# Packing the expert result table by unit number and remapping the positions used to read it back, in the routed FFN phase

A Trainium2 kernel in raw Bass, reviewed for correctness before it was run.

## The reference

~~~python
import numpy as np
import jax
import jax.numpy as jnp
def _softmax(x, axis=-1):
    return jax.nn.softmax(x, axis=axis)
def _gelu(x):
    return jax.nn.gelu(x, approximate=True)
def _silu(x):
    return jax.nn.silu(x)
def _sigmoid(x):
    return jax.nn.sigmoid(x)
def _layernorm(x, axis=-1, eps=1e-05):
    m = jnp.mean(x, axis=axis, keepdims=True)
    v = jnp.var(x, axis=axis, keepdims=True)
    return (x - m) / jnp.sqrt(v + eps)
def _scatter_add(tgt, idx, src, axis=0):
    return tgt.at[idx].add(src)
def _segment_sum(src, seg, n):
    return jax.ops.segment_sum(src, seg, n)
kernel_name = 'mk_flamingo_gated_d1_seqx_r2_c6c78f'
def setup_inputs(seed: int=0):
    np.random.seed(seed)
    _w = jnp.asarray
    def _rec_inputs():
        import jax
        import jax.numpy as jnp
        _rk = jax.random.key(seed)
        x = -0.0002928 + 1 * jax.random.normal(jax.random.fold_in(_rk, 1), (8, 512, 512), jnp.float32)
        _lenS = 512 - jax.random.randint(jax.random.fold_in(_rk, 7), (8,), 0, max(1, 512 // 4) + 1, jnp.int32)
        _lenS2 = 512 - jax.random.randint(jax.random.fold_in(_rk, 8), (8,), 0, max(1, 512 // 4) + 1, jnp.int32)
        _ctx_1024P = jax.random.normal(jax.random.fold_in(_rk, 11), (8, 16, 512), jnp.float32)
        _ctx_1024c = jax.random.dirichlet(jax.random.fold_in(_rk, 511), 0.3 * jnp.ones((16,), jnp.float32), (8, 512))
        _ctx_1024t = jnp.einsum('bsk,bkd->bsd', _ctx_1024c, _ctx_1024P)
        _ctx_1024t = _ctx_1024t * jax.lax.rsqrt(jnp.mean(jnp.square(_ctx_1024t)) + 1e-12) * 0.953939
        ctx_1024 = -1.52775e-05 + 0.999936 * (_ctx_1024t + 0.3 * jax.random.normal(jax.random.fold_in(_rk, 611), (8, 512, 512), jnp.float32))
        _g = jax.random.normal(jax.random.fold_in(_rk, 9001), (2, 1), jnp.float32)
        _g = jnp.sign(_g) * jnp.maximum(jnp.abs(_g), 1.0) + (_g == 0) * 1.0
        g_xattn = _g[0]
        g_ffn = _g[1]
        return (x, ctx_1024, g_xattn, g_ffn)
    x, ctx_1024, g_xattn, g_ffn = _rec_inputs()
    def _L0_xattn_setup():
        import jax, jax.numpy as jnp
        import numpy as np
        DIM = 512
        NUM_HEADS = 8
        HEAD_DIM = 64
        INNER = NUM_HEADS * HEAD_DIM
        key = jax.random.key(seed)
        ks = jax.random.split(key, 7)
        B, N, M = (8, 256, 2048)
        x = jax.random.normal(ks[0], (B, N, DIM), dtype=jnp.float32)
        context = jax.random.normal(ks[1], (B, M, DIM), dtype=jnp.float32)
        s_in = 1.0 / np.sqrt(DIM)
        s_inner = 1.0 / np.sqrt(INNER)
        Wq = jax.random.normal(ks[2], (DIM, INNER), dtype=jnp.float32) * s_in
        Wk = jax.random.normal(ks[3], (DIM, INNER), dtype=jnp.float32) * s_in
        Wv = jax.random.normal(ks[4], (DIM, INNER), dtype=jnp.float32) * s_in
        Wo = jax.random.normal(ks[5], (INNER, DIM), dtype=jnp.float32) * s_inner
        bo = jax.random.normal(ks[6], (DIM,), dtype=jnp.float32) * 0.01
        return {'x': x, 'context': context, 'Wq': Wq, 'Wk': Wk, 'Wv': Wv, 'Wo': Wo, 'bo': bo}
    _L0_xattn_all = _L0_xattn_setup()
    _L0_xattn_in = {k: v for k, v in _L0_xattn_all.items() if k in ('Wq', 'Wk', 'Wv', 'Wo', 'bo')}
    del _L0_xattn_all
    def _L0_ffn_setup():
        import jax, jax.numpy as jnp
        import numpy as np
        B, N, D, E, R, K = (4, 1024, 512, 8, 128, 2)
        key = jax.random.key(seed)
        ks = jax.random.split(key, 5)
        scale = 0.02
        return {'x': jax.random.normal(ks[0], (B, N, D), dtype=jnp.float32), 'gate_w': jax.random.normal(ks[1], (D, E), dtype=jnp.float32) * scale, 'Wu': jax.random.normal(ks[2], (E, D, R), dtype=jnp.float32) * scale, 'Wv': jax.random.normal(ks[3], (E, D, R), dtype=jnp.float32) * scale, 'Wo': jax.random.normal(ks[4], (E, R, D), dtype=jnp.float32) * scale}
    _L0_ffn_all = _L0_ffn_setup()
    _L0_ffn_in = {k: v for k, v in _L0_ffn_all.items() if k in ('gate_w', 'Wu', 'Wv', 'Wo')}
    del _L0_ffn_all
    return {'x': x, 'ctx_1024': ctx_1024, 'g_xattn': g_xattn, 'g_ffn': g_ffn, 'L0_xattn_Wq': _L0_xattn_in['Wq'], 'L0_xattn_Wk': _L0_xattn_in['Wk'], 'L0_xattn_Wv': _L0_xattn_in['Wv'], 'L0_xattn_Wo': _L0_xattn_in['Wo'], 'L0_xattn_bo': _L0_xattn_in['bo'], 'L0_ffn_gate_w': _L0_ffn_in['gate_w'], 'L0_ffn_Wu': _L0_ffn_in['Wu'], 'L0_ffn_Wv': _L0_ffn_in['Wv'], 'L0_ffn_Wo': _L0_ffn_in['Wo']}
def reference(x, ctx_1024, g_xattn, g_ffn, L0_xattn_Wq, L0_xattn_Wk, L0_xattn_Wv, L0_xattn_Wo, L0_xattn_bo, L0_ffn_gate_w, L0_ffn_Wu, L0_ffn_Wv, L0_ffn_Wo):
    import jax
    import jax.numpy as jnp
    def _L0_xattn_ref(x, context, Wq, Wk, Wv, Wo, bo):
        import jax, jax.numpy as jnp
        import numpy as np
        DIM = 512
        NUM_HEADS = 8
        HEAD_DIM = 64
        INNER = NUM_HEADS * HEAD_DIM
        B, N, _ = x.shape
        M = context.shape[1]
        scale = HEAD_DIM ** (-0.5)
        q = (x @ Wq).reshape(B, N, NUM_HEADS, HEAD_DIM).transpose(0, 2, 1, 3)
        k = (context @ Wk).reshape(B, M, NUM_HEADS, HEAD_DIM).transpose(0, 2, 1, 3)
        v = (context @ Wv).reshape(B, M, NUM_HEADS, HEAD_DIM).transpose(0, 2, 1, 3)
        attn = jax.nn.softmax(jnp.einsum('bhnd,bhmd->bhnm', q, k) * scale, axis=-1)
        out = jnp.einsum('bhnm,bhmd->bhnd', attn, v)
        out = out.transpose(0, 2, 1, 3).reshape(B, N, INNER)
        return out @ Wo + bo
    def _L0_ffn_ref(x, gate_w, Wu, Wv, Wo):
        import jax, jax.numpy as jnp
        import numpy as np
        B, N, D, E, R, K = (4, 1024, 512, 8, 128, 2)
        logits = jnp.einsum('bnd,de->bne', x, gate_w)
        topv, topi = jax.lax.top_k(logits, K)
        w = jax.nn.softmax(topv, axis=-1)
        u = jnp.einsum('bnd,edr->bner', x, Wu)
        v = jnp.einsum('bnd,edr->bner', x, Wv)
        s = jax.nn.silu(u) * v
        Y = jnp.einsum('bner,erd->bned', s, Wo)
        y_sel = jnp.take_along_axis(Y, topi[..., None], axis=2)
        out = jnp.einsum('bnkd,bnk->bnd', y_sel, w)
        return out
    x = x + jnp.tanh(g_xattn[0]) * _L0_xattn_ref(_layernorm(x, axis=-1), ctx_1024, L0_xattn_Wq, L0_xattn_Wk, L0_xattn_Wv, L0_xattn_Wo, L0_xattn_bo)
    x = x + jnp.tanh(g_ffn[0]) * _L0_ffn_ref(_layernorm(x, axis=-1), L0_ffn_gate_w, L0_ffn_Wu, L0_ffn_Wv, L0_ffn_Wo)
    return x
_drawn_inputs = setup_inputs
def setup_inputs(seed=0):
    import zlib
    import numpy as np
    out = dict(_drawn_inputs(seed))
    spreads = {}
    factors = {'L0_xattn_bo': 7.786,
     'L0_ffn_gate_w': 4.291,
     'L0_ffn_Wu': 3.765,
     'L0_ffn_Wv': 3.693,
     'L0_ffn_Wo': 3.691}
    for name, (base, spread) in spreads.items():
        noise = np.random.default_rng([zlib.crc32(name.encode()), seed]).standard_normal(out[name].shape)
        drawn = base * np.exp(spread * noise) if base else spread * noise
        out[name] = jnp.asarray(drawn.astype(out[name].dtype))
    for name, factor in factors.items():
        out[name] = (out[name] * factor).astype(out[name].dtype)
    return out
~~~

## The kernel before

This version passed the check below.

Parts that the change does not touch are left out, as marked.

~~~python
import concourse.bass as bass
from concourse import mybir
from contextlib import ExitStack
F32 = mybir.dt.float32
F16 = mybir.dt.float16
I32 = mybir.dt.int32
U32 = mybir.dt.uint32
ALU = mybir.AluOpType
ACT = mybir.ActivationFunctionType
AXX = mybir.AxisListType.X
P = 128
XS = 16.0
WS = 256.0
EPS = 1e-5
LN_CHAIN = 6
class Count:
    def __init__(self, value=0):
        self.set(value, value)
    def set(self, value, parity):
        self.value, self.parity = value, parity
    def take(self, n=1):
        now, self.bank = self.value, self.parity % 2
# ... lines 23 to 27 left out
LN_CONSTANTS = (0.25, -0.5, XS)
# ... lines 29 to 43 left out
def attention_phase(nc, x, ctx_in, g1, wq, wk, wv, wo, bo, x2_dram, ident, ln_cst):
    B, S, D = x.shape
    HD = 64
    KC = D // P
    TT = S // P
    PAIRS = D // P
    HB = 2 * PAIRS
    SC2 = XS * XS
    SHIFT = 44.0
    QS = 1.0 / WS
# ... lines 54 to 56 left out
    PRE_UNITS = 2 * TT + TT + 4
    BATCH_UNITS = 2 * 8 + 2 * 6
    MX_UNITS = 2 * TT + 1
    PRE_HI, BATCH_HI = 2 * TT + TT + 4, 24
    ctx = ExitStack()
    with ctx:
        sb = lambda name, shape, dt=F32: ctx.enter_context(nc.sbuf_tensor(name, shape, dt))
        ps = lambda name, shape, dt=F32: ctx.enter_context(nc.psum_tensor(name, shape, dt))
        sem = lambda name: ctx.enter_context(nc.semaphore(name))
        W = {n: (sb(f"w{n}_hi", [P, KC, D], F16), sb(f"w{n}_lo", [P, KC, D], F16)) for n in "qkvo"}
# ... lines 67 to 73 left out
        V = sb("V", [P, 2, TT, HB, 2 * HD + 1], F16)
# ... lines 75 to 77 left out
        O = [sb(f"O{r}", [P, TT, D]) for r in range(2)]
# ... lines 79 to 93 left out
        ST = ps("ST", [P, 2, S])
        MX = ps("MX", [P, 2, S])
        PV = ps("PV", [P, 2, 4, P])
        G = ps("G", [P, 2, S])
# ... lines 98 to 132 left out
        QK_DMAS = 12
# ... lines 134 to 152 left out
        def _(sp):
# ... lines 154 to 175 left out
            for t in range(TT):
                load_tile(0, t)
                if t == 0:
                    sp.dma_start(stage["q"][:], wq.rearrange("(c p) n -> p c n", p=P)).then_inc(w_ld["q"], 16)
                    sp.dma_start(stage["k"][:], wk.rearrange("(c p) n -> p c n", p=P)).then_inc(w_ld["k"], 16)
                    sp.dma_start(stage["v"][:], wv.rearrange("(c p) n -> p c n", p=P)).then_inc(w_ld["v"], 16)
            sp.dma_start(bo_b[:], bo.rearrange("(a n) -> a n", a=1).to_broadcast([P, D])).then_inc(const_ld, 16)
            sp.dma_start(gate[:, 0:1], g1.rearrange("(a n) -> a n", a=1).to_broadcast([P, 1])).then_inc(const_ld, 16)
            sp.wait_ge(w_ready, 1)
            sp.dma_start(stage["o"][:], wo.rearrange("(c p) n -> p c n", p=P)).then_inc(w_ld["o"], 16)
# ... lines 186 to 229 left out
        def _(pool):
# ... lines 231 to 234 left out
            def factors(b):
                pool.wait_ge(stats_ready, (b + 1) * TT)
                layernorm_factors(nc.gpsimd, link, stats, work, ln_cst, rs[:], nb[:], D).then_inc(ln_ready, 1)
            factors(0)
            pool.wait_ge(xn_ready, TT)
            factors(1)
            pool.wait_ge(tanh_done, 1)
            nc.gpsimd.tensor_scalar(tgbo[:], bo_b[:], gate[:, 1:2], None, ALU.mult).then_inc(tgbo_ready, 1)
            pool.wait_ge(tgbo_ready, 1)
            def step(b, j, r=0):
                known = isinstance(b, int)
                if not known or b > 0:
                    k = j % 2
                    pool.wait_ge(xr_ld[k], (b * 2 - 1 + j // 2) * 16)
                    since(pool, x2_st[k], (b * 2 - 1 + j // 2) * 16)
                    nc.gpsimd.tensor_tensor(xb[:, k, :], xr[:, k, :], tgbo[:], ALU.add).then_inc(xb_ready, 1)
                for hh in range(2):
                    hd = b * HB + 2 * j + hh
# ... lines 253 to 259 left out
            for j in range(4):
                k = j % 2
                pool.wait_ge(xr_ld[k], (B * 2 - 1 + j // 2) * 16)
                pool.wait_ge(x2_st[k], (B * 2 - 1 + j // 2) * 16)
                nc.gpsimd.tensor_tensor(xb[:, k, :], xr[:, k, :], tgbo[:], ALU.add).then_inc(xb_ready, 1)
        @block.scalar
        def _(act):
# ... lines 267 to 356 left out
        def _(dve):
# ... lines 358 to 363 left out
            def lo_part(dst, hi_view, scale):
# ... lines 365 to 369 left out
                nc.vector.scalar_tensor_tensor(out=dst, in0=src, scalar=scale, in1=hi_view,
                                               op0=ALU.mult, op1=ALU.subtract).then_inc(evacuated, 1)
            def statistics(t, use):
                dve.wait_ge(x_ld[t], use * 16)
# ... lines 374 to 378 left out
            def negate(n):
                dve.wait_ge(mx_taken, n)
                nc.vector.tensor_scalar(mneg[:], mx[:].rearrange("p h t -> p (h t)"), -1.0 / SC2, SHIFT,
                                        ALU.mult, ALU.add).then_inc(mneg_ready, 1)
            def max_rows(n, odd):
                dve.wait_ge(mx_filled, n + 1)
# ... lines 385 to 389 left out
            def v_lo(t, r):
                u = unit.take()
                dve.wait_ge(hi_done, hi.take() + 1)
                nc.vector.scalar_tensor_tensor(
                    out=V[:, r, t, :, HD + 1:], in0=G[:, unit.bank, :].rearrange("p (h d) -> p h d", d=HD), scalar=QS,
                    in1=V[:, r, t, :, 0:HD], op0=ALU.mult, op1=ALU.subtract).then_inc(evacuated, 1)
            def head_out(hd, j, hh, r):
                dve.wait_ge(pv_done, hd + 1)
                link(nc.vector.reciprocal(rec[:, hh, :], PV[:, hh, :, HD:HD + 1].rearrange("p t o -> p (t o)")))
                h = 2 * j + hh
                nc.vector.tensor_tensor(O[r][:, :, h * HD:(h + 1) * HD], PV[:, hh, :, 0:HD],
                                        rec[:, hh, :].unsqueeze(2).to_broadcast([P, TT, HD]),
                                        ALU.mult).then_inc(o_ready, 1)
            def probs_lo(hd, hh, c):
                dve.wait_ge(ph_ready, hd * 4 + c + 1)
                nc.vector.tensor_tensor(Pl[:, hh, c, :], P32[:, c, :], Ph[:, hh, c, :],
                                        ALU.subtract).then_inc(pl_vec, 1)
            def x2_rows(w, j, uses):
# ... lines 408 to 411 left out
                nc.vector.scalar_tensor_tensor(out=x2t[:, j % 2, :], in0=G[:, unit.bank, :], scalar=gate[:, 2:3],
                                               in1=xb[:, j % 2, :], op0=ALU.mult, op1=ALU.add).then_inc(evacuated, 1)
            def weight_lo(n, k):
                dve.wait_ge(w_hi, k + 1)
                nc.vector.scalar_tensor_tensor(out=W[n][1][:].rearrange("p c n -> p (c n)"),
                                               in0=stage[n][:].rearrange("p c n -> p (c n)"), scalar=WS,
                                               in1=W[n][0][:].rearrange("p c n -> p (c n)"),
                                               op0=ALU.mult, op1=ALU.subtract).then_inc(w_ready, 1)
            for t in range(TT):
                statistics(t, 1)
# ... lines 422 to 434 left out
            dve.wait_ge(tanh_done, 1)
            nc.vector.tensor_scalar(gate[:, 2:3], gate[:, 1:2], 1.0 / (XS * WS), None, ALU.mult).then_inc(gate_ready, 1)
            dve.wait_ge(gate_ready, 1)
            for t in range(TT):
# ... lines 439 to 503 left out
        def _(pe):
# ... lines 505 to 596 left out
            def step(b, j, r=0):
# ... lines 598 to 603 left out
                s, use = slot_and_use(b, j + 1)
                qk_r = r if j < 2 else nr
                def maxima(*ks):
                    for k in ks:
# ... lines 608 to 611 left out
                def side(t):
                    if j < 2:
                        x_tile(t, b * 4 + 4 + t)
                        c_tile(t, b + 2)
                    else:
                        u, g = bank()
                        product(g, v_parts(t, nr)).then_inc(filled, 1)
                def last_head(*ts):
                    for t in ts:
                        if w or j:
                            weighted(hd - 1, (2 * j - 1) % HB, r if j else nr, t)
                for k in range(4):
                    n = "qk"[k // 2]
# ... lines 625 to 665 left out
def ffn_phase(nc, x2_dram, g2, gate_w, wu, wv, wo, out, ident, ln_cst):
    B, S, D = x2_dram.shape
    E, _, R = wu.shape
    KC = D // P
    TT = S // P
    K = 2
    ROWS = B * S
    UNITS = ROWS * K // S + E - 1
    LISTED = UNITS + 2
    SPARE = LISTED - ROWS * K // S
    BLOCKS = E * B + SPARE
    TK = TT * K
    x2_d = x2_dram.rearrange("b (t p) d -> b p t d", p=P)
    out_d = out.rearrange("b (t p) d -> b p t d", p=P)
    xn_dram = nc.dram_tensor("xn_scratch", (ROWS, D), F32, kind="Internal").ap()
    xn_d = xn_dram.rearrange("(b t p) d -> b p t d", t=TT, p=P)
    ids_dram = nc.dram_tensor("row_number_table", (BLOCKS * S, 1), U32, kind="Internal").ap()
    ids_d = ids_dram.rearrange("(s p k) o -> s p (k o)", p=P, k=TT)
    y_dram = nc.dram_tensor("result_table", (BLOCKS * S, D), F32, kind="Internal").ap()
    y_d = y_dram.rearrange("(s p k) d -> s p k d", p=P, k=TT)
    ctx = ExitStack()
    with ctx:
        sb = lambda name, shape, dt=F32: ctx.enter_context(nc.sbuf_tensor(name, shape, dt))
        ps = lambda name, shape, dt=F32: ctx.enter_context(nc.psum_tensor(name, shape, dt))
        sem = lambda name: ctx.enter_context(nc.semaphore(name))
        stage = {n: sb(f"f{n}_stage", [P, E, D]) for n in "uvo"}
        g_stage = sb("gate_w_stage", [P, KC, E])
        W = {n: (sb(f"f{n}_hi", [P, E, D], F16), sb(f"f{n}_lo", [P, E, D], F16)) for n in "uvo"}
        Wg = (sb("fg_hi", [P, KC, E], F16), sb("fg_lo", [P, KC, E], F16))
        halves = lambda z: z[:].rearrange("p (r t) d -> p r t d", r=2)
        xg, y_sb, res = halves(stage["u"]), halves(stage["v"]), halves(stage["v"])
        yg = (stage["o"], stage["u"])
        x2s = sb("x2s", [P, B, TT, D])
        xn = sb("xn2", [P, 2, TT, D])
        xT = (sb("x2T_hi", [P, 2, KC, S], F16), sb("x2T_lo", [P, 2, KC, S], F16))
        th = sb("th", [P, S])
        s32 = sb("s32", [P, S])
        sT = (sb("sT_hi", [P, S], F16), sb("sT_lo", [P, S], F16))
# ... lines 704 to 709 left out
        took = sb("took", [P, 1])
        idx = sb("idx", [P, TT, 8], U32)
        idf = sb("idf", [P, TT, K])
        gap = sb("gap", [P, TT])
        gexp = sb("gexp", [P, TT])
        den = sb("den", [P, TT])
        w12 = sb("w12", [P, TT, K])
        w_all = sb("w_all", [P, B, TK])
        chosen = sb("chosen", [P, TT, K, E])
        both = sb("both", [P, TT, E], F16)
        rank = sb("rank", [P, TT, E])
        place = sb("place", [P, TT, K, E])
        pos_f = sb("pos_f", [P, TK])
        pos_st = sb("pos_staged", [P, 2, TK], U32)
        tok_st = sb("row_numbers_staged", [P, 2, TT], U32)
        pos_all = sb("pos_all", [P, B, TK], U32)
        tokid = sb("tokid", [P, B * TT], U32)
        base = sb("base", [P, E])
        start0 = sb("start0", [P, E])
        tri = sb("tri", [P, P], F16)
        ones = sb("ones", [P, P], F16)
        tri32 = sb("tri32", [P, P])
        ones32 = sb("ones32", [P, P])
        iota = sb("iota", [P, E])
        thr = sb("thr", [P, B])
        unit_no = sb("unit_no", [P, LISTED])
        cmp = sb("cmp", [P, E, B])
        nt = sb("nt", [P, E])
        cum = sb("cum", [P, 4, E])
        ucmp = sb("ucmp", [P, LISTED, E])
        ucmp2 = sb("ucmp2", [P, LISTED, E])
        ue = sb("ue", [P, LISTED])
        uw = sb("uw", [P, 2, LISTED])
        unit_expert = sb("unit_expert", [P, LISTED], U32)
        unit_block = sb("unit_block", [P, LISTED], U32)
        zeros = sb("zeros", [P, BLOCKS * S // P], U32)
        idt = sb("unit_row_numbers", [P, 2, TT], U32)
        junk = sb("junk", [P, 1])
        gate = sb("gate2", [P, 3])
        U = ps("U", [P, S])
        Vp = ps("Vp", [P, S])
        M = ps("M", [P, 2, S])
        Y = ps("Y", [P, TT, D])
        L, RK = U, Vp
        g_ld = sem("gate_w_loaded")
        w_ld = [sem(f"expert{e}_loaded") for e in range(E)]
        const_ld = sem("f_constants_loaded")
        consts = sem("f_constants_written")
        tanh_done, gate_ready = sem("f_tanh_done"), sem("f_gate_ready")
        w_hi, w_ready = sem("f_weight_hi"), sem("f_weights_ready")
        x_ld = [sem(f"x2_loaded{r}") for r in range(2)]
        xn_st = [sem(f"xn_stored{r}") for r in range(2)]
        zero_st = sem("table_cleared")
        chain, pool_chain, held = sem("f_vector_chain"), sem("f_pool_chain"), sem("pool_held")
        stats_ready, ln_ready, xn_ready = sem("f_stats_ready"), sem("f_ln_ready"), sem("f_xn_ready")
        m_filled, t_hi, m_free = sem("transposes_filled"), sem("xT_hi_written"), sem("transposes_taken")
        l_filled, l_free = sem("logits_filled"), sem("logits_taken")
        gap_ready, exp_ready = sem("logit_gap_ready"), sem("gap_exp_ready")
        both_ready, rk_filled, pos_ready = sem("choices_ready"), sem("ranks_filled"), sem("places_ready")
        scattered = [sem(f"row_numbers_scattered{r}") for r in range(2)]
        table_ready = sem("unit_table_ready")
        idt_ld = [sem(f"unit_rows_loaded{r}") for r in range(2)]
        xg_ld = [sem(f"rows_gathered{r}") for r in range(2)]
        u_filled, v_filled = sem("u_filled"), sem("v_filled")
        tanh_ready, a_done, s_done = sem("tanh_ready"), sem("u_bank_free"), sem("v_bank_free")
        s_hi, s_lo = sem("sT_hi_written"), sem("sT_lo_written")
        y_filled, y_taken = sem("y_tiles_done"), sem("y_tiles_taken")
        y_st = [sem(f"y_stored{r}") for r in range(2)]
        yg_ld = [sem(f"results_gathered{r}") for r in range(2)]
        half_done, out_ready = sem("first_results_added"), sem("out_ready")
# ... lines 780 to 786 left out
                group(i * 2 + 1, 1, i)
            group(B - 2, 0, B // 2 - 1)
            group(B - 1, 1, B // 2 - 1)
        def units(eng, unit):
            unit(0, 0, 0)
            unit(1, 1, 0)
            with eng.Fori(1, (UNITS - 1) // 2) as i:
                unit(i * 2, 0, i)
                unit(i * 2 + 1, 1, i)
            for s in range((UNITS - 1) // 2 * 2, UNITS):
                unit(s, s % 2, s // 2)
        known = lambda v: isinstance(v, int)
        @block.sync
        def _(sp):
            for f in range(2):
                sp.dma_start(x2s[:, f], x2_d[f]).then_inc(x_ld[f], 16)
            sp.dma_start(g_stage[:], gate_w.rearrange("(c p) e -> p c e", p=P)).then_inc(g_ld, 16)
            sp.dma_start(gate[:, 0:1], g2.rearrange("(a n) -> a n", a=1).to_broadcast([P, 1])).then_inc(const_ld, 16)
            for r in range(2):
                sp.sem_inc(y_st[r], 16)
            sp.wait_ge(consts, 1)
            sp.dma_start(ids_dram.rearrange("(p k) o -> p (k o)", p=P), zeros[:]).then_inc(zero_st, 16)
            def group(f, r, half):
                sp.wait_ge(xn_ready, f + 1)
                sp.dma_start(xn_d[f], xn[:, r]).then_inc(xn_st[r], 16)
                if not known(f) or f < B - 2:
                    sp.dma_start(x2s[:, f + 2],
                                 x2_d[f + 2]).then_inc(x_ld[r], 16)
                if known(f) and f < 2:
                    for e in range(f * E // 2, (f + 1) * E // 2):
                        for n, w in (("u", wu), ("v", wv)):
                            sp.dma_start(stage[n][:, e, :].rearrange("p (c r) -> p c r", c=KC),
                                         w[e].rearrange("(c p) r -> p c r", p=P)).then_inc(w_ld[e], 16)
                        sp.dma_start(stage["o"][:, e, :], wo[e]).then_inc(w_ld[e], 16)
            groups(sp, group)
            def row_numbers(s, r, use=0):
                o = sp.value_load(unit_block[0:1, s:s + 1] if known(s) else unit_block[0:1, bass.ds(s, 1)],
                                  min_val=0, max_val=BLOCKS - 1)
                since(sp, xg_ld[r], use * (TT * 16))
                sp.dma_start(idt[:, r], ids_d[o]).then_inc(idt_ld[r], 16)
            def store(s, r):
                o = sp.value_load(unit_block[0:1, s:s + 1] if known(s) else unit_block[0:1, bass.ds(s, 1)],
                                  min_val=0, max_val=BLOCKS - 1)
                sp.wait_ge(y_taken, s * TT + TT)
                sp.dma_start(y_d[o], y_sb[:, r]).then_inc(y_st[r], 16)
            for r in range(2):
                sp.wait_ge(scattered[r], B // 2 * TK * 16)
            sp.wait_ge(table_ready, 2)
            row_numbers(0, 0)
            row_numbers(1, 1)
            def unit(s, r, half):
                if not known(s) or s < UNITS - 2:
                    row_numbers(s + 2, r, half + 1)
                if not known(s) or s > 0:
                    store(s - 1, 1 - r)
            units(sp, unit)
            store(UNITS - 1, (UNITS - 1) % 2)
            def result(f, r, half):
                sp.wait_ge(out_ready, f + 1)
                sp.dma_start(out_d[f], res[:, r]).then_inc(st[r], 16)
            groups(sp, result)
            for r in range(2):
                sp.wait_ge(st[r], B // 2 * 16)
        @block.gpsimd
        def _(pool):
            links = Count(0)
# ... lines 853 to 855 left out
            def hold(n):
                since(pool, held, n)
                nc.gpsimd.tensor_tensor(junk[:], ones32[:, 0:1], ones32[:, 0:1], ALU.mult).then_inc(held, 1)
            def factors(f, r):
                links.set(f * LN_CHAIN, 0)
                pool.wait_ge(stats_ready, f + 1)
                layernorm_factors(nc.gpsimd, link, stats[:, r], work[:, r], ln_cst, rs[:, r], nb[:, r], D).then_inc(ln_ready, 1)
            def scatter(f, r):
                pool.wait_ge(pos_ready, f + 1)
                hold(f)
                for j in range(TK):
                    nc.gpsimd.indirect_dma_start(ids_dram, bass.IndirectOffsetOnAxis(pos_st[:, r, j:j + 1], 0),
                                                 tok_st[:, r, j // K:j // K + 1], None).then_inc(scattered[r], 16)
            nc.gpsimd.iota(iota[:], [[1, E]], base=0, channel_multiplier=0,
                           allow_small_or_imprecise_dtypes=True)
            nc.gpsimd.iota(start0[:], [[ROWS, E]], base=0, channel_multiplier=0,
                           allow_small_or_imprecise_dtypes=True)
            nc.gpsimd.iota(thr[:], [[S, B]], base=0, channel_multiplier=0,
                           allow_small_or_imprecise_dtypes=True)
            nc.gpsimd.iota(unit_no[:], [[1, LISTED]], base=0, channel_multiplier=0,
                           allow_small_or_imprecise_dtypes=True)
            nc.gpsimd.iota(tokid[:], [[P, B * TT]], base=0, channel_multiplier=1)
            nc.gpsimd.memset(zeros[:], 0).then_inc(consts, 1)
            nc.gpsimd.memset(ones32[:], 1.0).then_inc(consts, 1)
            pool.wait_ge(consts, 2)
            nc.gpsimd.affine_select(out=tri32[:], in_=ones32[:], compare_op=ALU.is_gt, fill=0.0, base=0,
                                    pattern=[[1, P]], channel_multiplier=-1).then_inc(consts, 1)
            factors(0, 0)
            factors(1, 1)
            pool.wait_ge(zero_st, 16)
            def group(f, r, half):
                if not known(f) or f < B - 2:
                    factors(f + 2, r)
                if not known(f) or f > 0:
                    scatter(f - 1, 1 - r)
            groups(pool, group)
            scatter(B - 1, 1)
            def gather(s, r, half):
                pool.wait_ge(idt_ld[r], half * 16 + 16)
                since(pool, m_filled, (s + (B - 1)) * KC)
                hold(s + B)
                for t in range(TT):
                    nc.gpsimd.indirect_dma_start(xg[:, r, t, :], None, xn_dram,
                                                 bass.IndirectOffsetOnAxis(idt[:, r, t:t + 1], 0)).then_inc(xg_ld[r], 16)
            for r in range(2):
                pool.wait_ge(xn_st[r], B // 2 * 16)
            pool.wait_ge(w_ready, 1 + 3 * E)
            units(pool, gather)
            def pair(f, r, half):
                links.set(B * LN_CHAIN + f if known(f) else f + B * LN_CHAIN, 0)
                since(pool, yg_ld[r], half * (TK * 16))
                link(nc.gpsimd.tensor_copy(pos_st[:, r], pos_all[:, f]))
                since(pool, out_ready, f - 1)
                hold(f + (B + UNITS))
                for j in range(TK):
                    nc.gpsimd.indirect_dma_start(yg[r][:, j, :], None, y_dram,
                                                 bass.IndirectOffsetOnAxis(pos_st[:, r, j:j + 1], 0)).then_inc(yg_ld[r], 16)
            pool.wait_ge(y_st[0], ((UNITS + 1) // 2 + 1) * 16)
            pool.wait_ge(y_st[1], (UNITS // 2 + 1) * 16)
            groups(pool, pair)
        @block.scalar
        def _(act):
            def weight_hi(e):
                act.wait_ge(w_ld[e], 3 * 16)
                for n in "uvo":
                    nc.scalar.activation(W[n][0][:, e, :], stage[n][:, e, :], ACT.Copy, scale=WS).then_inc(w_hi, 1)
            def normalise(f, r, half):
                act.wait_ge(ln_ready, f + 1)
                since(act, xn_st[r], half * 16)
                for t in range(TT):
# ... lines 926 to 953 left out
            def results(s, r, half):
                act.wait_ge(y_st[r], half * 16 + 16)
                for t in range(TT):
                    act.wait_ge(y_filled, s * TT + (t + 1))
                    nc.scalar.activation(y_sb[:, r, t, :], Y[:, t, :], ACT.Copy).then_inc(y_taken, 1)
            def unit(s, r, half):
                act.wait_ge(u_filled, s + 1)
                nc.scalar.activation(th[:], U[:], ACT.Tanh, scale=0.5 / (XS * WS)).then_inc(tanh_ready, 1)
                more = not known(s) or s < UNITS - 1
                if more:
                    for c in range(KC):
# ... lines 965 to 970 left out
            units(act, unit)
            results(UNITS - 1, (UNITS - 1) % 2, (UNITS - 1) // 2)
        @block.vector
        def _(dve):
# ... lines 975 to 978 left out
            def low(src, hi, lo):
                return nc.vector.scalar_tensor_tensor(out=lo, in0=src, scalar=WS, in1=hi, op0=ALU.mult,
                                                      op1=ALU.subtract).then_inc(w_ready, 1)
            def weight_lo(e):
# ... lines 983 to 994 left out
            def best_two(f):
                dve.wait_ge(l_filled, f + 1)
                nc.vector.tensor_scalar(lg[:].rearrange("p t e -> p (t e)"), L[:, 0:TT * E], 1.0 / (XS * WS), None,
                                        ALU.mult).then_inc(l_free, 1)
                dve.wait_ge(l_free, f + 1)
                nc.vector.tensor_copy(took[:], lg[:, 0, 0:1])
# ... lines 1001 to 1009 left out
                link(nc.vector.tensor_tensor(chosen[:].rearrange("p t k e -> p (t k) e"),
                                             iota[:].unsqueeze(1).to_broadcast([P, TK, E]),
                                             idf[:].rearrange("p t k -> p (t k)").unsqueeze(2).to_broadcast([P, TK, E]),
                                             ALU.is_equal))
                nc.vector.tensor_tensor(both[:], chosen[:, :, 0, :], chosen[:, :, 1, :], ALU.add).then_inc(both_ready, 1)
            def places(f, r, half):
                dve.wait_ge(exp_ready, f + 1)
                link(nc.vector.tensor_scalar(den[:], gexp[:], 1.0, None, ALU.add))
                first, second = (w12[:, :, k:k + 1].rearrange("p t o -> p (t o)") for k in range(K))
                link(nc.vector.reciprocal(first, den[:]))
                link(nc.vector.tensor_tensor(second, gexp[:], first, ALU.mult))
                nc.vector.tensor_scalar(w_all[:, f], w12[:].rearrange("p t k -> p (t k)"), gate[:, 2:3], None, ALU.mult)
                dve.wait_ge(rk_filled, f + 1)
                link(nc.vector.tensor_tensor(rank[:], RK[:, 0:TT * E].rearrange("p (t e) -> p t e", e=E),
                                        base[:].unsqueeze(1).to_broadcast([P, TT, E]), ALU.add))
                nc.vector.tensor_tensor(base[:], base[:], RK[:, TT * E:(TT + 1) * E], ALU.add)
                for k in range(K):
                    last = nc.vector.tensor_tensor(place[:, :, k, :], chosen[:, :, k, :], rank[:], ALU.mult)
                link(last)
                link(nc.vector.tensor_reduce(pos_f[:], place[:].rearrange("p t k e -> p (t k) e"), AXX, ALU.add))
                if r == 0:
                    since(dve, scattered[0], half * (TK * 16))
                nc.vector.tensor_copy(pos_all[:, f], pos_f[:])
                nc.vector.tensor_copy(pos_st[:, r], pos_f[:])
                nc.vector.tensor_copy(tok_st[:, r], tokid[:, f * TT:(f + 1) * TT] if known(f)
                                      else tokid[:, bass.ds(f * TT, TT)]).then_inc(pos_ready, 1)
            def unit_table():
                spread_e = lambda z: z.unsqueeze(1).to_broadcast([P, LISTED, E])
                spread_u = lambda z: z.unsqueeze(2).to_broadcast([P, LISTED, E])
                link(nc.vector.tensor_tensor(nt[:], base[:], start0[:], ALU.subtract))
                link(nc.vector.tensor_tensor(cmp[:], nt[:].unsqueeze(2).to_broadcast([P, E, B]),
                                             thr[:].unsqueeze(1).to_broadcast([P, E, B]), ALU.is_gt))
                link(nc.vector.tensor_reduce(cum[:, 0, :], cmp[:], AXX, ALU.add))
                for k, d in enumerate((1, 2, 4)):
                    nc.vector.tensor_copy(cum[:, k + 1, 0:d], cum[:, k, 0:d])
                    link(nc.vector.tensor_tensor(cum[:, k + 1, d:E], cum[:, k, d:E], cum[:, k, 0:E - d], ALU.add))
                link(nc.vector.tensor_tensor(ucmp[:], spread_e(cum[:, 3, :]), spread_u(unit_no[:]), ALU.is_le))
                nc.vector.tensor_reduce(ue[:], ucmp[:], AXX, ALU.add)
                link(nc.vector.tensor_tensor(ucmp2[:], ucmp[:], spread_e(cum[:, 0, :]), ALU.mult))
                link(nc.vector.tensor_reduce(uw[:, 0, :], ucmp2[:], AXX, ALU.add))
                nc.vector.tensor_scalar(unit_expert[:], ue[:], float(E - 1), None, ALU.min).then_inc(table_ready, 1)
                link(nc.vector.tensor_tensor(uw[:, 1, :], unit_no[:], uw[:, 0, :], ALU.subtract))
                nc.vector.scalar_tensor_tensor(out=unit_block[:], in0=ue[:], scalar=float(B), in1=uw[:, 1, :],
                                               op0=ALU.mult, op1=ALU.add).then_inc(table_ready, 1)
            nc.vector.memset(ones[:], 1.0)
            dve.wait_ge(consts, 3)
# ... lines 1056 to 1061 left out
            dve.wait_ge(tanh_done, 1)
            nc.vector.tensor_scalar(gate[:, 2:3], gate[:, 1:2], 1.0 / (XS * WS), None, ALU.mult).then_inc(gate_ready, 1)
            dve.wait_ge(gate_ready, 1)
            dve.wait_ge(consts, 4)
            ROUTE_LINKS = 10
            def group(f, r, half):
# ... lines 1068 to 1083 left out
                if r == 1:
                    since(dve, scattered[1], half * (TK * 16))
            groups(dve, group)
            links.set((B - 1) * ROUTE_LINKS, 0)
# ... lines 1088 to 1093 left out
            def unit(s, r, half):
                more = not known(s) or s < UNITS - 1
                dve.wait_ge(tanh_ready, s + 1)
                nc.vector.scalar_tensor_tensor(out=th[:], in0=th[:], scalar=1.0, in1=U[:], op0=ALU.add,
                                               op1=ALU.mult).then_inc(a_done, 1)
                if more:
                    for c in range(2):
                        transposed_lo((s + (B + 1)) * KC, 1 - r, c)
                dve.wait_ge(a_done, s + 1)
                dve.wait_ge(v_filled, s + 1)
                nc.vector.scalar_tensor_tensor(out=s32[:], in0=th[:], scalar=XS * 0.5 / (XS * WS) ** 2, in1=Vp[:],
                                               op0=ALU.mult, op1=ALU.mult).then_inc(s_done, 1)
                if more:
                    for c in range(2, KC):
                        transposed_lo((s + (B + 1)) * KC, 1 - r, c)
                dve.wait_ge(s_hi, s + 1)
                nc.vector.tensor_tensor(sT[1][:], s32[:], sT[0][:], ALU.subtract).then_inc(s_lo, 1)
            units(dve, unit)
            def combine(f, r, half):
                dve.wait_ge(yg_ld[r], half * (TK * 16) + TK * 16)
                since(dve, st[r], half * 16)
                w = w_all[:, f]
                for t in range(TT):
                    last = nc.vector.scalar_tensor_tensor(out=res[:, r, t, :], in0=yg[r][:, t * K, :],
                                                          scalar=w[:, t * K:t * K + 1], in1=x2s[:, f][:, t, :],
                                                          op0=ALU.mult, op1=ALU.add)
                last.then_inc(half_done, 1)
                dve.wait_ge(half_done, f + 1)
                for t in range(TT):
                    last = nc.vector.scalar_tensor_tensor(out=res[:, r, t, :], in0=yg[r][:, t * K + 1, :],
                                                          scalar=w[:, t * K + 1:t * K + 2], in1=res[:, r, t, :],
                                                          op0=ALU.mult, op1=ALU.add)
                last.then_inc(out_ready, 1)
            groups(dve, combine)
        @block.tensor
        def _(pe):
            PASSES = ((0, 0), (0, 1), (1, 0))
# ... lines 1131 to 1144 left out
            def ranks(f):
                pe.wait_ge(both_ready, f + 1)
                since(pe, pos_ready, f)
                for t in range(TT + 1):
                    for k in range(min(t + 1, TT)):
                        last = nc.tensor.matmul(RK[:, t * E:(t + 1) * E], tri[:] if k == t else ones[:], both[:, k, :],
                                                start=k == 0, stop=k == min(t, TT - 1))
                last.then_inc(rk_filled, 1)
# ... lines 1153 to 1166 left out
            def up(n, dst, e, r, done):
                parts = [(m, a, c) for c in range(KC) for m, a in PASSES]
                for k, (m, a, c) in enumerate(parts):
                    w = W[n][m][:, bass.ds(e, 1), c * P:(c + 1) * P].rearrange("p o n -> p (o n)")
                    last = nc.tensor.matmul(dst[:], w, xT[a][:, r, c, :], start=k == 0, stop=k == len(parts) - 1)
                last.then_inc(done, 1)
            def expert_of(s):
                return pe.value_load(unit_expert[0:1, s:s + 1] if known(s) else unit_expert[0:1, bass.ds(s, 1)],
                                     min_val=0, max_val=E - 1)
            def down(s, e):
                pe.wait_ge(s_lo, s + 1)
                for t in range(TT):
                    since(pe, y_taken, s * TT + (t + 1 - TT))
                    for a, m in PASSES:
                        w = W["o"][m][:, bass.ds(e, 1), :].rearrange("p o n -> p (o n)")
                        last = nc.tensor.matmul(Y[:, t, :], sT[a][:, t * P:(t + 1) * P], w,
                                                start=(a, m) == PASSES[0], stop=(a, m) == PASSES[-1])
# ... lines 1184 to 1188 left out
            def unit(s, r, half):
                more = not known(s) or s < UNITS - 1
                e = expert_of(s)
                pe.wait_ge(m_free, (s + (B + 1)) * KC)
# ... lines 1193 to 1205 left out
            units(pe, unit)
            down(UNITS - 1, expert_of(UNITS - 1))
def program(nc, x, ctx_1024, g_xattn, g_ffn, wq, wk, wv, wo, bo, gate_w, wu, wvf, wof, out):
    x2_dram = nc.dram_tensor("x2_scratch", tuple(x.shape), F32, kind="Internal").ap()
    with nc.sbuf_tensor("identity", [P, P], F32) as ident, nc.semaphore("identity_ready") as ident_ready, \
            nc.sbuf_tensor("ln_constants", [P, len(LN_CONSTANTS), 4], F32) as ln_cst:
        with nc.Block() as block:
            @block.vector
            def _(dve):
                for k, value in enumerate(LN_CONSTANTS):
                    nc.vector.memset(ln_cst[:, k, :], value)
            @block.gpsimd
            def _(pool):
                nc.gpsimd.memset(ident[:], 1.0).then_inc(ident_ready, 1)
                pool.wait_ge(ident_ready, 1)
                nc.gpsimd.affine_select(out=ident[:], in_=ident[:], compare_op=ALU.is_equal, fill=0.0, base=0,
# ... lines 1222 to 1225 left out
_INS = ["x", "ctx_1024", "g_xattn", "g_ffn", "L0_xattn_Wq", "L0_xattn_Wk", "L0_xattn_Wv", "L0_xattn_Wo",
        "L0_xattn_bo", "L0_ffn_gate_w", "L0_ffn_Wu", "L0_ffn_Wv", "L0_ffn_Wo"]
def kernel(**inputs):
# ... lines 1229 to 1234 left out
    for name in _INS:
        a = _np.ascontiguousarray(inputs[name])
        arrays[f"in_{name}_dram"] = a
        args.append(nc.dram_tensor(f"in_{name}_dram", a.shape, _mybir.dt.from_np(a.dtype), kind="ExternalInput").ap())
    out = nc.dram_tensor("out_0_dram", (8, 512, 512), _mybir.dt.float32, kind="ExternalOutput").ap()
# ... lines 1240 to 1243 left out
~~~

## The change

The result table in DRAM shrinks from one region of `B` blocks per expert, plus spares, to one block per processed unit, so `UNITS * S` rows replace `BLOCKS * S`. Unit `s` stores straight to `y_d[s]`, and the store no longer loads a block number. After the unit loop the vector engine turns each token's sparse position into a packed one by adding, for every earlier expert, that expert's block count times `S` minus `B * S`. The zero tile that clears the row-number table is cut to a quarter and sent four times, which pays for the new SBUF tiles.

~~~diff
--- before.py
+++ after.py
@@ -680,9 +680,9 @@
     xn_dram = nc.dram_tensor("xn_scratch", (ROWS, D), F32, kind="Internal").ap()
     xn_d = xn_dram.rearrange("(b t p) d -> b p t d", t=TT, p=P)
     ids_dram = nc.dram_tensor("row_number_table", (BLOCKS * S, 1), U32, kind="Internal").ap()
     ids_d = ids_dram.rearrange("(s p k) o -> s p (k o)", p=P, k=TT)
-    y_dram = nc.dram_tensor("result_table", (BLOCKS * S, D), F32, kind="Internal").ap()
+    y_dram = nc.dram_tensor("result_table", (UNITS * S, D), F32, kind="Internal").ap()
     y_d = y_dram.rearrange("(s p k) d -> s p k d", p=P, k=TT)
     ctx = ExitStack()
     with ctx:
         sb = lambda name, shape, dt=F32: ctx.enter_context(nc.sbuf_tensor(name, shape, dt))
@@ -721,9 +721,13 @@
         place = sb("place", [P, TT, K, E])
         pos_f = sb("pos_f", [P, TK])
         pos_st = sb("pos_staged", [P, 2, TK], U32)
         tok_st = sb("row_numbers_staged", [P, 2, TT], U32)
-        pos_all = sb("pos_all", [P, B, TK], U32)
+        pos_all = sb("pos_all", [P, B * TK])
+        y_cmp = th[:, 0:B * TK * (E - 1)].rearrange("p (n e) -> p n e", e=E - 1)
+        y_off = sb("y_off", [P, B * TK])
+        y_step = sb("y_step", [P, E - 1])
+        y_pos = sb("y_pos", [P, B * TK], U32)
         tokid = sb("tokid", [P, B * TT], U32)
         base = sb("base", [P, E])
         start0 = sb("start0", [P, E])
         tri = sb("tri", [P, P], F16)
@@ -741,9 +745,9 @@
         ue = sb("ue", [P, LISTED])
         uw = sb("uw", [P, 2, LISTED])
         unit_expert = sb("unit_expert", [P, LISTED], U32)
         unit_block = sb("unit_block", [P, LISTED], U32)
-        zeros = sb("zeros", [P, BLOCKS * S // P], U32)
+        zeros = sb("zeros", [P, BLOCKS * S // P // TT], U32)
         idt = sb("unit_row_numbers", [P, 2, TT], U32)
         junk = sb("junk", [P, 1])
         gate = sb("gate2", [P, 3])
         U = ps("U", [P, S])
@@ -760,8 +764,9 @@
         x_ld = [sem(f"x2_loaded{r}") for r in range(2)]
         xn_st = [sem(f"xn_stored{r}") for r in range(2)]
         zero_st = sem("table_cleared")
         chain, pool_chain, held = sem("f_vector_chain"), sem("f_pool_chain"), sem("pool_held")
+        y_pos_ready = sem("result_places_ready")
         stats_ready, ln_ready, xn_ready = sem("f_stats_ready"), sem("f_ln_ready"), sem("f_xn_ready")
         m_filled, t_hi, m_free = sem("transposes_filled"), sem("xT_hi_written"), sem("transposes_taken")
         l_filled, l_free = sem("logits_filled"), sem("logits_taken")
         gap_ready, exp_ready = sem("logit_gap_ready"), sem("gap_exp_ready")
@@ -795,8 +800,10 @@
                 unit(i * 2 + 1, 1, i)
             for s in range((UNITS - 1) // 2 * 2, UNITS):
                 unit(s, s % 2, s // 2)
         known = lambda v: isinstance(v, int)
+        def cols(z, f, n):
+            return z[:, f * n:(f + 1) * n] if known(f) else z[:, bass.ds(f * n, n)]
         @block.sync
         def _(sp):
             for f in range(2):
                 sp.dma_start(x2s[:, f], x2_d[f]).then_inc(x_ld[f], 16)
@@ -804,9 +811,10 @@
             sp.dma_start(gate[:, 0:1], g2.rearrange("(a n) -> a n", a=1).to_broadcast([P, 1])).then_inc(const_ld, 16)
             for r in range(2):
                 sp.sem_inc(y_st[r], 16)
             sp.wait_ge(consts, 1)
-            sp.dma_start(ids_dram.rearrange("(p k) o -> p (k o)", p=P), zeros[:]).then_inc(zero_st, 16)
+            for t in range(TT):
+                sp.dma_start(ids_dram.rearrange("(t p k) o -> t p (k o)", t=TT, p=P)[t], zeros[:]).then_inc(zero_st, 16)
             def group(f, r, half):
                 sp.wait_ge(xn_ready, f + 1)
                 sp.dma_start(xn_d[f], xn[:, r]).then_inc(xn_st[r], 16)
                 if not known(f) or f < B - 2:
@@ -824,12 +832,10 @@
                                   min_val=0, max_val=BLOCKS - 1)
                 since(sp, xg_ld[r], use * (TT * 16))
                 sp.dma_start(idt[:, r], ids_d[o]).then_inc(idt_ld[r], 16)
             def store(s, r):
-                o = sp.value_load(unit_block[0:1, s:s + 1] if known(s) else unit_block[0:1, bass.ds(s, 1)],
-                                  min_val=0, max_val=BLOCKS - 1)
                 sp.wait_ge(y_taken, s * TT + TT)
-                sp.dma_start(y_d[o], y_sb[:, r]).then_inc(y_st[r], 16)
+                sp.dma_start(y_d[s], y_sb[:, r]).then_inc(y_st[r], 16)
             for r in range(2):
                 sp.wait_ge(scattered[r], B // 2 * TK * 16)
             sp.wait_ge(table_ready, 2)
             row_numbers(0, 0)
@@ -881,9 +887,9 @@
             nc.gpsimd.affine_select(out=tri32[:], in_=ones32[:], compare_op=ALU.is_gt, fill=0.0, base=0,
                                     pattern=[[1, P]], channel_multiplier=-1).then_inc(consts, 1)
             factors(0, 0)
             factors(1, 1)
-            pool.wait_ge(zero_st, 16)
+            pool.wait_ge(zero_st, TT * 16)
             def group(f, r, half):
                 if not known(f) or f < B - 2:
                     factors(f + 2, r)
                 if not known(f) or f > 0:
@@ -903,14 +909,15 @@
             units(pool, gather)
             def pair(f, r, half):
                 links.set(B * LN_CHAIN + f if known(f) else f + B * LN_CHAIN, 0)
                 since(pool, yg_ld[r], half * (TK * 16))
-                link(nc.gpsimd.tensor_copy(pos_st[:, r], pos_all[:, f]))
+                link(nc.gpsimd.tensor_copy(pos_st[:, r], cols(y_pos, f, TK)))
                 since(pool, out_ready, f - 1)
                 hold(f + (B + UNITS))
                 for j in range(TK):
                     nc.gpsimd.indirect_dma_start(yg[r][:, j, :], None, y_dram,
                                                  bass.IndirectOffsetOnAxis(pos_st[:, r, j:j + 1], 0)).then_inc(yg_ld[r], 16)
+            pool.wait_ge(y_pos_ready, 1)
             pool.wait_ge(y_st[0], ((UNITS + 1) // 2 + 1) * 16)
             pool.wait_ge(y_st[1], (UNITS // 2 + 1) * 16)
             groups(pool, pair)
         @block.scalar
@@ -1028,12 +1035,11 @@
                 link(last)
                 link(nc.vector.tensor_reduce(pos_f[:], place[:].rearrange("p t k e -> p (t k) e"), AXX, ALU.add))
                 if r == 0:
                     since(dve, scattered[0], half * (TK * 16))
-                nc.vector.tensor_copy(pos_all[:, f], pos_f[:])
+                nc.vector.tensor_copy(cols(pos_all, f, TK), pos_f[:])
                 nc.vector.tensor_copy(pos_st[:, r], pos_f[:])
-                nc.vector.tensor_copy(tok_st[:, r], tokid[:, f * TT:(f + 1) * TT] if known(f)
-                                      else tokid[:, bass.ds(f * TT, TT)]).then_inc(pos_ready, 1)
+                nc.vector.tensor_copy(tok_st[:, r], cols(tokid, f, TT)).then_inc(pos_ready, 1)
             def unit_table():
                 spread_e = lambda z: z.unsqueeze(1).to_broadcast([P, LISTED, E])
                 spread_u = lambda z: z.unsqueeze(2).to_broadcast([P, LISTED, E])
                 link(nc.vector.tensor_tensor(nt[:], base[:], start0[:], ALU.subtract))
@@ -1108,8 +1114,15 @@
                         transposed_lo((s + (B + 1)) * KC, 1 - r, c)
                 dve.wait_ge(s_hi, s + 1)
                 nc.vector.tensor_tensor(sT[1][:], s32[:], sT[0][:], ALU.subtract).then_inc(s_lo, 1)
             units(dve, unit)
+            link(nc.vector.tensor_scalar(y_step[:], cum[:, 0, 0:E - 1], float(S), float(-B * S), ALU.mult, ALU.add))
+            link(nc.vector.tensor_tensor(y_cmp, pos_all[:].unsqueeze(2).to_broadcast([P, B * TK, E - 1]),
+                                         start0[:, 1:E].unsqueeze(1).to_broadcast([P, B * TK, E - 1]), ALU.is_ge))
+            link(nc.vector.tensor_tensor(y_cmp, y_cmp, y_step[:].unsqueeze(1).to_broadcast([P, B * TK, E - 1]),
+                                         ALU.mult))
+            link(nc.vector.tensor_reduce(y_off[:], y_cmp, AXX, ALU.add))
+            nc.vector.tensor_tensor(y_pos[:], pos_all[:], y_off[:], ALU.add).then_inc(y_pos_ready, 1)
             def combine(f, r, half):
                 dve.wait_ge(yg_ld[r], half * (TK * 16) + TK * 16)
                 since(dve, st[r], half * 16)
                 w = w_all[:, f]
~~~

## The check

The check is the build for the chip, then a run in the instruction-level simulator with its race detector on. The run must end, and the outputs must be finite and agree with the reference within bounds. The ways it can end:

A. it passes
B. a data race: two accesses to the same memory (SBUF, PSUM or DRAM) that nothing orders, a PSUM bank conflict among them
C. a semaphore race: a wait that different increments can meet, or an increment or clear that is not ordered with a wait and can change what the wait sees
D. deadlock or hang: instructions wait on each other for ever, whether the build finds the cycle, the simulator stops, or the run times out
E. NaN or inf turns up in an output or on the way
F. wrong values: finite, but they differ from the reference by more than the check allows
G. a read of memory that was never written or still holds another tile's data, or an access out of bounds
H. the build refuses the kernel: no space, an operand or instruction that the hardware rules do not allow, or a check of the builder such as low-precision accumulation
I. the chip stops the program with an error

## The review, before the run

Sizes: B=8, S=512, E=8, TT=4, TK=8, ROWS=4096, UNITS=23, LISTED=25, BLOCKS=73.

**Mapping.** A sparse position is `e*4096 + rank`. `unit_block` is `ue*B + (s - cum_before)`, so unit `s` handles block `s - cum_before` of expert `e`. The packed row is therefore `pos + Σ_{e'<e}(tiles[e']*512 - 4096)`.
- `y_step` is `cum[:, 0, 0:E-1]*S - B*S`. `cum[:, 0, :]` holds the per-expert tile counts, and the prefix steps write only slots 1 to 3.
- `pos_all >= start0[:, 1:E]` is true exactly for `e' < e`. A top-2 choice gives an expert at most 4096 rows, so its positions stay below the next start.
- All values are integers below 2^24, so fp32 is exact. The U32 output from fp32 inputs has a precedent in `unit_block`.
- Inside a block, the `(s p k)` layout is the same for `ids_d` and `y_d`.

**Table bounds and initialisation.** The sum of `ceil(n_e/512)` is at most 16+7=23. Stores run for `s` = 0 to 22, so all 23 blocks are written. Surplus units process row 0 from zeroed spare blocks and store finite data that nobody selects. In the loop, `store(s - 1, ...)` uses `i*2-1` and `i*2` for i=1..10, which stays within 1..20. Dynamic DRAM indices of this kind already appear in `out_d[f]` and `x2_d[f + 2]`.

**`th` reused as `y_cmp`.** It needs 64*7=448 columns of 512. ACT's last write of `th` is unit 22, and DVE has waited for `tanh_ready` at 23. ACT issues nothing that touches `th` afterwards. DVE's last read of `th` feeds `s32`. The `s_hi` wait comes after it, so the overwrite is ordered.

**Vector chain.** Each new dependent operation goes through `link`. The visible body of `unit` makes no link and never resets the counter. A link hidden in `transposed_lo` would already need a per-trip reset. The trace-time count therefore continues from `unit_table`. `combine` uses `half_done`, not the chain.

**`pos_all` writes to reads.** The copy carries no increment of its own. However, `pos_ready` follows it on the same engine, and so do the linked operations of `unit_table`. Those waits precede the new reads.

**`y_pos` to the Pool engine.** One increment of `y_pos_ready` meets one wait at 1, placed before `groups(pool, pair)`. DVE needs nothing from `pair` before that increment, since all gathers for the units were issued earlier. There is no cycle. The `pos_st` rewrite keeps its old ordering.

**Result reads.** The waits on `y_st` are 13*16 and 12*16. They count 12 and 11 stores plus the initial `sem_inc`, and are unchanged. They also still protect `res`, which shares its storage with `y_sb`.

**Clearing the table.** 73*512 = 4*128*73, which matches `zeros` of [128, 73]. Four DMAs give 64, and `pool.wait_ge(zero_st, TT * 16)` needs all of it. No partial value is used. SP still waits for `consts` before reading `zeros`.

**Space.** `zeros` drops by 876 bytes per partition. `y_off`, `y_pos` and `y_step` add about 540. `pos_all` keeps its size. One more semaphore is small against the 256 on the core that the Trainium skill's overview page gives, of which some are reserved.

**Build legality.** The broadcasts and the X-axis reduction copy forms already used for `chosen`, `cmp` and `pos_f`. All operands start at partition 0. `cols` with `bass.ds` generalises the existing `tokid` slice, including its `f - 1` expressions.

The least trusted place is the link count after the unit loop, because `link` and `transposed_lo` are among the lines left out. Next is the new dynamic `y_d[s]` index. The visible code closes both well enough.

Chances: A 90%, B 3%, C 1%, D 1%, E 0.5%, F 2%, G 1%, H 1%, I 0.5%.

Forecast: A

## The result

The version passed the check.

## An earlier try

An earlier version of this change was refused by the build:

~~~text
AssertionError: ran out of SBUF while allocating tensor zeros (dt.uint32[128, 292]); need 1168B, have 28B (base=229316, top=229344)
  line 1252, in kernel: program(nc, *args, out)
  line 1237, in program: ffn_phase(nc, x2_dram, g_ffn, gate_w, wu, wvf, wof, out, ident, ln_cst)
  line 749, in ffn_phase: zeros = sb("zeros", [P, BLOCKS * S // P], U32)
  line 688, in <lambda>: sb = lambda name, shape, dt=F32: ctx.enter_context(nc.sbuf_tensor(name, shape, dt))
~~~

From that version to this one:

~~~diff
--- before.py
+++ after.py
@@ -717,19 +717,19 @@
         w_all = sb("w_all", [P, B, TK])
         chosen = sb("chosen", [P, TT, K, E])
         both = sb("both", [P, TT, E], F16)
         rank = sb("rank", [P, TT, E])
         place = sb("place", [P, TT, K, E])
         pos_f = sb("pos_f", [P, TK])
         pos_st = sb("pos_staged", [P, 2, TK], U32)
         tok_st = sb("row_numbers_staged", [P, 2, TT], U32)
         pos_all = sb("pos_all", [P, B * TK])
-        y_cmp = sb("y_cmp", [P, B * TK, E - 1])
+        y_cmp = th[:, 0:B * TK * (E - 1)].rearrange("p (n e) -> p n e", e=E - 1)
         y_off = sb("y_off", [P, B * TK])
         y_step = sb("y_step", [P, E - 1])
         y_pos = sb("y_pos", [P, B * TK], U32)
         tokid = sb("tokid", [P, B * TT], U32)
         base = sb("base", [P, E])
         start0 = sb("start0", [P, E])
         tri = sb("tri", [P, P], F16)
         ones = sb("ones", [P, P], F16)
         tri32 = sb("tri32", [P, P])
@@ -740,19 +740,19 @@
         cmp = sb("cmp", [P, E, B])
         nt = sb("nt", [P, E])
         cum = sb("cum", [P, 4, E])
         ucmp = sb("ucmp", [P, LISTED, E])
         ucmp2 = sb("ucmp2", [P, LISTED, E])
         ue = sb("ue", [P, LISTED])
         uw = sb("uw", [P, 2, LISTED])
         unit_expert = sb("unit_expert", [P, LISTED], U32)
         unit_block = sb("unit_block", [P, LISTED], U32)
-        zeros = sb("zeros", [P, BLOCKS * S // P], U32)
+        zeros = sb("zeros", [P, BLOCKS * S // P // TT], U32)
         idt = sb("unit_row_numbers", [P, 2, TT], U32)
         junk = sb("junk", [P, 1])
         gate = sb("gate2", [P, 3])
         U = ps("U", [P, S])
         Vp = ps("Vp", [P, S])
         M = ps("M", [P, 2, S])
         Y = ps("Y", [P, TT, D])
         L, RK = U, Vp
         g_ld = sem("gate_w_loaded")
@@ -806,19 +806,20 @@
         @block.sync
         def _(sp):
             for f in range(2):
                 sp.dma_start(x2s[:, f], x2_d[f]).then_inc(x_ld[f], 16)
             sp.dma_start(g_stage[:], gate_w.rearrange("(c p) e -> p c e", p=P)).then_inc(g_ld, 16)
             sp.dma_start(gate[:, 0:1], g2.rearrange("(a n) -> a n", a=1).to_broadcast([P, 1])).then_inc(const_ld, 16)
             for r in range(2):
                 sp.sem_inc(y_st[r], 16)
             sp.wait_ge(consts, 1)
-            sp.dma_start(ids_dram.rearrange("(p k) o -> p (k o)", p=P), zeros[:]).then_inc(zero_st, 16)
+            for t in range(TT):
+                sp.dma_start(ids_dram.rearrange("(t p k) o -> t p (k o)", t=TT, p=P)[t], zeros[:]).then_inc(zero_st, 16)
             def group(f, r, half):
                 sp.wait_ge(xn_ready, f + 1)
                 sp.dma_start(xn_d[f], xn[:, r]).then_inc(xn_st[r], 16)
                 if not known(f) or f < B - 2:
                     sp.dma_start(x2s[:, f + 2],
                                  x2_d[f + 2]).then_inc(x_ld[r], 16)
                 if known(f) and f < 2:
                     for e in range(f * E // 2, (f + 1) * E // 2):
                         for n, w in (("u", wu), ("v", wv)):
@@ -881,19 +882,19 @@
                            allow_small_or_imprecise_dtypes=True)
             nc.gpsimd.iota(tokid[:], [[P, B * TT]], base=0, channel_multiplier=1)
             nc.gpsimd.memset(zeros[:], 0).then_inc(consts, 1)
             nc.gpsimd.memset(ones32[:], 1.0).then_inc(consts, 1)
             pool.wait_ge(consts, 2)
             nc.gpsimd.affine_select(out=tri32[:], in_=ones32[:], compare_op=ALU.is_gt, fill=0.0, base=0,
                                     pattern=[[1, P]], channel_multiplier=-1).then_inc(consts, 1)
             factors(0, 0)
             factors(1, 1)
-            pool.wait_ge(zero_st, 16)
+            pool.wait_ge(zero_st, TT * 16)
             def group(f, r, half):
                 if not known(f) or f < B - 2:
                     factors(f + 2, r)
                 if not known(f) or f > 0:
                     scatter(f - 1, 1 - r)
             groups(pool, group)
             scatter(B - 1, 1)
             def gather(s, r, half):
                 pool.wait_ge(idt_ld[r], half * 16 + 16)
@@ -1109,23 +1110,23 @@
                 nc.vector.scalar_tensor_tensor(out=s32[:], in0=th[:], scalar=XS * 0.5 / (XS * WS) ** 2, in1=Vp[:],
                                                op0=ALU.mult, op1=ALU.mult).then_inc(s_done, 1)
                 if more:
                     for c in range(2, KC):
                         transposed_lo((s + (B + 1)) * KC, 1 - r, c)
                 dve.wait_ge(s_hi, s + 1)
                 nc.vector.tensor_tensor(sT[1][:], s32[:], sT[0][:], ALU.subtract).then_inc(s_lo, 1)
             units(dve, unit)
             link(nc.vector.tensor_scalar(y_step[:], cum[:, 0, 0:E - 1], float(S), float(-B * S), ALU.mult, ALU.add))
-            link(nc.vector.tensor_tensor(y_cmp[:], pos_all[:].unsqueeze(2).to_broadcast([P, B * TK, E - 1]),
+            link(nc.vector.tensor_tensor(y_cmp, pos_all[:].unsqueeze(2).to_broadcast([P, B * TK, E - 1]),
                                          start0[:, 1:E].unsqueeze(1).to_broadcast([P, B * TK, E - 1]), ALU.is_ge))
-            link(nc.vector.tensor_tensor(y_cmp[:], y_cmp[:], y_step[:].unsqueeze(1).to_broadcast([P, B * TK, E - 1]),
+            link(nc.vector.tensor_tensor(y_cmp, y_cmp, y_step[:].unsqueeze(1).to_broadcast([P, B * TK, E - 1]),
                                          ALU.mult))
-            link(nc.vector.tensor_reduce(y_off[:], y_cmp[:], AXX, ALU.add))
+            link(nc.vector.tensor_reduce(y_off[:], y_cmp, AXX, ALU.add))
             nc.vector.tensor_tensor(y_pos[:], pos_all[:], y_off[:], ALU.add).then_inc(y_pos_ready, 1)
             def combine(f, r, half):
                 dve.wait_ge(yg_ld[r], half * (TK * 16) + TK * 16)
                 since(dve, st[r], half * 16)
                 w = w_all[:, f]
                 for t in range(TT):
                     last = nc.vector.scalar_tensor_tensor(out=res[:, r, t, :], in0=yg[r][:, t * K, :],
                                                           scalar=w[:, t * K:t * K + 1], in1=x2s[:, f][:, t, :],
                                                           op0=ALU.mult, op1=ALU.add)
~~~

## Which parts matter

Each of these was run through the same check:

- the change without its part at lines 799 to 808 (from `@block.sync`) of the kernel before: was refused by the build ("AssertionError: in_.size() = 9344, out.size() = 37376 in_.shape = (128, 73), out.shape = (128, 292) /   line 1250, in kernel: program(nc, *args, out) /   line 1235, in program: ffn_phase(nc, x2_dram, g_ffn, gate_w, wu, wvf, wof, out, ident, ln_cst)")
- the change without its part at lines 828 to 885 (from `o = sp.value_load(unit_block[0:1, s:s + 1] if known(s) else unit_block`) of the kernel before: was refused by the build ("IndexError: For AP AP { tensor: Py(0x7f02a9a6b1a0), offset: Int(0), ap: BoxedI64Pairs([[262144, 23], [2048, 128], [512, 4], [1, 512]]), const_val: None, runtime_checks: RuntimeChecks(None), dep_tracking_offset: None }, index RuntimeValue(val=RegisterHandle(name="SP_tmp_load_unit_block_10835", engine=SP), min_val=0, max_val=72, guaranteed_mod_val=0, out_of_modulus=1) for dimension 0 may be out of range [0, 23): dim is bounded by [0, 72]. This range may be overly conservative - you can refine it with nc.s_assert_within/ge/le() /   line 850, in _: units(sp,")
- the change without its part at lines 1032 to 1112 (from `nc.vector.tensor_copy(pos_all[:, f], pos_f[:])`) of the kernel before: was refused by the build ("AssertionError: tensor_copy free size mismatch: AP[0] has 1 elements per partition, AP[1] has 8 elements per partition /   line 1093, in _: groups(dve, group) /   line 789, in groups: group(1, 1, 0)")

## Why

The riskiest places hold as follows. With 8 experts, `S` = 512 and `B` = 8, `UNITS` is 23 and `BLOCKS` is 73.

**Table size and store index.** The block counts of 8 experts sharing 8192 rows add up to at most 23, so `UNITS * S` rows are enough. `sp.dma_start(y_d[s], y_sb[:, r])` writes blocks 0 to 22. The run that kept the old store was refused with "dim is bounded by [0, 72]" against "[0, 23)". The store therefore had to change with the table, and the build accepted the new index.

**Remap.** A sparse position is the expert number times 4096 plus a rank. `start0[:, 1:E]` compared with `ALU.is_ge` selects exactly the earlier experts. `y_step` then adds `tiles*512 - 4096` for each of them. The values are integers below 2^24, so fp32 keeps them exact. With a strict comparison, a rank of 0 in any expert after the first would miss one step, and unless that step is 0 its position would be wrong (not run).

**`th` as scratch.** `y_cmp` uses 448 of 512 columns of `th`. ACT's last write of `th` is the last unit's tanh, and DVE waits for it with `dve.wait_ge(tanh_ready, s + 1)`. DVE's last read feeds `s32`, and `dve.wait_ge(s_hi, s + 1)` comes after that read. With the remap directly before `units(dve, unit)`, nothing in the printed code would keep the first unit's tanh from writing `th` while `y_cmp` is in use (not run).

**Space.** The earlier try gave `y_cmp` a tile of its own, 64 × 7 × 4 = 1792 bytes per partition. The build refused `zeros`: "need 1168B, have 28B". The shorter `zeros` alone needs 292 bytes and still would not fit in 28, so the reuse of `th` decides. Without the separate `y_cmp`, about 1820 bytes would be free at that point. By that count the long `zeros` would fit too, but that mix was not run.

**Clearing the row-number table.** Four slices of 128 × 73 words cover 73 × 512 entries. Keeping the single old DMA was refused ("in_.size() = 9344, out.size() = 37376"). `pool.wait_ge(zero_st, TT * 16)` takes the full 64. Left at 16, increments of different clears could meet the wait, which is a semaphore race (not run).

**Pool and DVE at the hand-over.** In code order, Pool finishes `units(pool, gather)`, waits on `y_pos_ready`, and then runs `groups(pool, pair)`. DVE finishes `units(dve, unit)`, increments `y_pos_ready`, and only then enters `combine`, which waits for `yg_ld`. Pool waits for DVE first, and DVE needs nothing from `pair` before its increment. With the remap after `groups(dve, combine)`, each would wait for the other (not run).

**Stores before result gathers.** The waits of 13*16 and 12*16 on `y_st` match 12 and 11 stores plus the initial `sem_inc` each.

**Shape of `pos_all`.** The flat tile needs `cols`. The run that kept `pos_all[:, f]` was refused with "AP[0] has 1 elements per partition, AP[1] has 8".

All three left-out runs stopped in the build. They show which edits belong together, but test neither the remap's numbers nor the ordering. For those there is only the passing run and the reading above. The bodies of `link` and `transposed_lo` are left out, so the count of the vector chain after the unit loop rests on the pass.

## On a chip

The pass does not show the new stores, clears and gathers under chip timing. The order of clears before scatters and of stores before gathers rests on the code waiting for full multiples of 16 (`TT * 16` and the `y_st` counts), and the Trainium skill's "DMA: Bandwidth & Descriptors" says that only the full count means that all data has landed. No run on a chip and no timing is shown.

## The review in hindsight

The forecast was right. The deciding steps were the bound of 23 blocks, the proof that `start0[:, 1:E]` with `is_ge` picks exactly the earlier experts, and the placing of the `th` overwrite after the `s_hi` wait.

The space paragraph was right: the version before fitted, and 876 bytes less in `zeros` against about 540 more is a net saving. It did not say that keeping `y_cmp` inside `th` avoids 1792 bytes; by the count from the earlier try, a separate `y_cmp` would not have fitted even with the shorter `zeros`.

The review justified `y_d[s]` partly by similar indices elsewhere in the kernel. The stronger ground is the range it also worked out, since the build checks a dynamic index against the size of the dimension.

It rightly named the link count as the least certain place.

## What to carry to other kernels

When a DRAM table is repacked, change the store index, the bound of that index and the positions used to read it back together; the build here refused a runtime index bounded by 72 on a dimension of 23. When new SBUF tiles go into a nearly full kernel, count bytes per partition against what is free, and look for a tile whose last reader and last writer are already ordered before the new writer, and check that any later writer of it is ordered after the new reader. When one DMA is split into several on one semaphore, raise the wait to the full sum, because the Trainium skill says that a partial count does not tell which bytes have landed.
